# A change to a kernel

A Trainium2 kernel in raw Bass. Each change is traced through the code before it is run; then its result is given, and at the end why.

## The inputs

The reference program's inputs, by name, type and shape:

~~~text
L0_attn_x: float32 [2, 1024, 128]
L0_attn_w_qkv: float32 [384, 128]
L0_attn_w_out: float32 [128, 128]
L0_attn_b_out: float32 [128]
L0_ffn_Wg: float32 [128, 8]
L0_ffn_w1: float32 [128, 512]
L0_ffn_w2: float32 [512, 128]
L1_attn_in_proj_w: float32 [512, 128]
L1_attn_in_proj_b: float32 [512]
L1_attn_conv_w: float32 [256, 1, 4]
L1_attn_conv_b: float32 [256]
L1_attn_x_proj_w: float32 [40, 256]
L1_attn_dt_proj_w: float32 [256, 8]
L1_attn_dt_proj_b: float32 [256]
L1_attn_A_log: float32 [256, 16]
L1_attn_D_param: float32 [256]
L1_attn_out_proj_w: float32 [128, 256]
L1_attn_out_proj_b: float32 [128]
L1_ffn_w_up: float32 [512, 128]
L1_ffn_w_down: float32 [128, 512]
~~~

## The kernel

This version passes the check below. Parts that the changes do not touch are left out, as marked.

~~~python
from contextlib import ExitStack
import concourse.bass as bass
from concourse import mybir
F32 = mybir.dt.float32
BF16 = mybir.dt.bfloat16
ALU = mybir.AluOpType
ACT = mybir.ActivationFunctionType
AX = mybir.AxisListType
P = 128
CH = 512
TPC = CH // P
LN_EPS = 1e-5
RMS_EPS = 1e-8
F32_EPS = 1.1920928955078125e-07
MASKED = -1.0e30
FREE = 2
def macaron_kernel(nc, x_in, w_qkvT, w_outT, b_out, Wg, w1, w2, in_wT, in_b, conv_w, conv_b,
                   xp_wT, dt_wT, dt_b, A_log, D_param, op_wT, op_b, upT, downT, out):
    B, L, D = x_in.shape
    T = B * L
    NT = T // P
    NC = T // CH
    TPB = L // P
    E = Wg.shape[1]
    DFF = w1.shape[1]
    KB = DFF // P
    H, HD, WIN = 16, 8, 64
    JG = 4
    HPG = H // JG
    DI = in_wT.shape[1] // 2
    HV = DI // P
    DC = conv_w.shape[1]
    NS = A_log.shape[1]
    RK = dt_wT.shape[0]
# ... lines 35 to 37 left out
    with ExitStack() as ctx:
        def sb(name, shape, dt=F32):
            return ctx.enter_context(nc.sbuf_tensor(name, shape, dt))
        def sem(name):
            return ctx.enter_context(nc.semaphore(name))
# ... lines 43 to 58 left out
        alog = sb("alog", [P, HV * NS])
        aneg = sb("aneg", [P, HV * NS])
# ... lines 61 to 65 left out
        ones = sb("ones", [P, P])
# ... lines 67 to 80 left out
        rr = sb("rr", [P, TPC])
        nscale = sb("nscale", [P, TPC])
        xn = sb("xn", [P, CH])
        xT = sb("xT", [P, CH])
        hT = sb("hT", [P, KB, CH])
        hsq = sb("hsq", [P, KB, CH])
        top = sb("top", [P, TPC, 8])
        topd = sb("topd", [P, TPC, 8])
        tope = sb("tope", [P, TPC, 8])
        gz = sb("gz", [P, 8, TPC])
        g12 = sb("g12", [P, TPC, 2])
        gn = sb("gn", [P, TPC, 2])
        gs = sb("gs", [P, TPC])
        aw = sb("aw", [P, DFF])
        asum = sb("asum", [P, 2])
        thr = sb("thr", [P, 4])
# ... lines 97 to 124 left out
        bank = [ctx.enter_context(nc.psum_tensor(f"bank{i}", [P, 512], F32)) for i in range(4)]
        bk45 = ctx.enter_context(nc.psum_tensor("bk45", [P, 1024], F32))
        bk67 = ctx.enter_context(nc.psum_tensor("bk67", [P, 1024], F32))
        psT, psD = bk45[:, 0:512], bk45[:, 512:1024]
        psG, psQ = bk67[:, 0:512], bk67[:, 512:1024]
        w_in = sem("w_in")
        x_inp = sem("x_inp")
# ... lines 132 to 136 left out
        set_pe = sem("set_pe")
        set_act = sem("set_act")
        set_dve = sem("set_dve")
        set_dve_step = sem("set_dve_step")
        out_done = sem("out_done")
        def layer_norm_semaphores(name, ternary=False):
            return {
                "stats": sem(name + "_stats"),
# ... lines 145 to 149 left out
                "xpose": sem(name + "_xpose"),
            }
        class Ffn:
            def __init__(self, name, ternary, w_up, w_down, func):
                self.ternary, self.w_up, self.w_down, self.func = ternary, w_up, w_down, func
                self.ln = layer_norm_semaphores(name, ternary)
                self.xn, self.xpose = self.ln["xn"], self.ln["xpose"]
                self.xT = sem(name + "_xT")
                self.up = sem(name + "_up")
                self.h = sem(name + "_h")
                self.gstep = sem(name + "_gstep")
                self.down = sem(name + "_down")
                self.xupd = sem(name + "_xupd")
                if ternary:
                    self.hsq = sem(name + "_hsq")
                    self.ssq = sem(name + "_ssq")
                    self.gsum = sem(name + "_gsum")
                    self.rms = sem(name + "_rms")
                else:
                    self.logit = sem(name + "_logit")
                    self.topd = sem(name + "_topd")
                    self.tope = sem(name + "_tope")
                    self.scale = sem(name + "_scale")
        moe0 = Ffn("moe0", False, w1s, w2s, ACT.Relu)
        moe1 = Ffn("moe1", False, w1s, w2s, ACT.Relu)
        ter0 = Ffn("ter0", True, wup, wdn, ACT.Gelu)
        ter1 = Ffn("ter1", True, wup, wdn, ACT.Gelu)
        at = {k: sem("at_" + k) for k in (
            "xw", "xsh", "qkv", "qk", "v", "s", "max", "nmax", "exp",
            "rden", "p", "pt", "pts", "pvg", "pv", "cx", "op", "xupd", "ksh")} | layer_norm_semaphores("at")
        m1 = {k: sem("m1_" + k) for k in (
            "xT", "proj", "xb", "cstep", "conv", "u", "g")} | layer_norm_semaphores("m1")
        m2 = {k: sem("m2_" + k) for k in (
            "xp", "s3step", "r3", "xd", "dt", "ea", "eb", "ln", "dstep", "delta",
# ... lines 184 to 188 left out
        def xs(tok0, n):
            return x[:, bass.ds(tok0, n)]
        carried = [0]
        def carry_wait_vector():
            carried[0] += 1
            nc.vector.tensor_copy(carrier[:, carried[0]:carried[0] + 1], half[:, 0:1])
        def stepper(eng, s, base):
            count = [0]
            def link(ins):
                count[0] += 1
                ins.then_inc(s, 1)
                eng.wait_ge(s, base + count[0])
            return link
        LN_DVE = {False: 1, True: 4}
        def ln_stats(dve, r, idx, tok0, nt, ternary):
            link = stepper(dve, r["ln_step"], idx * LN_DVE[ternary])
            for i in range(nt):
                last = nc.vector.bn_stats(stats[:, i, :], xs(tok0 + i * D, D))
            link(last)
            carry_wait_vector()
            for i in range(nt):
                last = nc.vector.bn_aggr(mv[:, i, :], stats[:, i, :])
            last.then_inc(r["stats"], 1)
        def ln_apply(dve, r, idx, tok0, nt, ternary):
            dve.wait_ge(r["rstd"], idx + 1)
            scale = powers[:, 0:nt]
            if ternary:
                link = stepper(dve, r["ln_step"], idx * LN_DVE[ternary] + 1)
                link(nc.vector.tensor_tensor(rr[:, 0:nt], powers[:, TPC:TPC + nt], powers[:, 0:nt], ALU.mult))
                carry_wait_vector()
                nc.vector.tensor_scalar(rr[:, 0:nt], rr[:, 0:nt], RMS_EPS, None, ALU.add).then_inc(r["ln_step"], 1)
                dve.wait_ge(r["ln_step"], idx * LN_DVE[ternary] + 3)
                nc.vector.reciprocal(sd[:, 0:nt], rr[:, 0:nt]).then_inc(r["ln_step"], 1)
                dve.wait_ge(r["ln_step"], idx * LN_DVE[ternary] + 4)
                scale = nscale[:, 0:nt]
                nc.vector.tensor_tensor(scale, powers[:, 0:nt], sd[:, 0:nt], ALU.mult).then_inc(r["nscale"], 1)
                dve.wait_ge(r["nscale"], idx + 1)
            if not isinstance(idx, int) or idx > 0:
                dve.wait_ge(r["xpose"], idx)
            for i in range(nt):
                last = nc.vector.tensor_scalar(xn[:, i * D:(i + 1) * D], xs(tok0 + i * D, D), mv[:, i, 0:1],
                                               scale[:, i:i + 1], ALU.subtract, ALU.mult)
            last.then_inc(r["xn"], 1)
        def ln_pool(pool, r, idx, nt, ternary):
            pool.wait_ge(r["stats"], idx + 1)
            last = nc.gpsimd.tensor_tensor(veps[:, 0:nt], mv[:, 0:nt, 1], lneps[:, 0:nt], ALU.add)
            n = nt
            if ternary:
                last = nc.gpsimd.tensor_tensor(veps[:, TPC:2 * TPC], mv[:, :, 1], zeros[:, 0:TPC], ALU.add)
                n = 2 * TPC
            last.then_inc(r["veps"], 1)
            pool.wait_ge(r["veps"], idx + 1)
            nc.gpsimd.tensor_tensor(powers[:, 0:n], veps[:, 0:n], lnpow[:, 0:n], ALU.pow).then_inc(r["rstd"], 1)
        def ffn_vector(dve, f, before, count):
            dve.wait_ge(before, count)
            def gate(c):
                link = stepper(dve, f.gstep, c * 8)
                dve.wait_ge(f.logit, c + 1)
                carry_wait_vector()
                for i in range(TPC):
                    last = nc.vector.max(top[:, i, :], psG[:, i * 8:(i + 1) * 8])
                link(last)
                nc.vector.tensor_tensor(topd[:, :, :], top[:, :, :], top[:, :, 0:1].to_broadcast([P, TPC, 8]),
                                        ALU.subtract).then_inc(f.topd, 1)
                dve.wait_ge(f.tope, c + 1)
                link(nc.vector.tensor_reduce(gz[:, 0, :], tope[:, :, :], AX.X, ALU.add))
                link(nc.vector.reciprocal(gz[:, 1, :], gz[:, 0, :]))
                link(nc.vector.tensor_tensor(g12[:, :, :], tope[:, :, 0:2],
                                             gz[:, 1, :].rearrange("p (i o) -> p i o", o=1).to_broadcast([P, TPC, 2]),
                                             ALU.mult))
                link(nc.vector.tensor_tensor(gz[:, 2, :], g12[:, :, 0], g12[:, :, 1], ALU.add))
                link(nc.vector.tensor_scalar(gz[:, 3, :], gz[:, 2, :], F32_EPS, 2.0, ALU.max, ALU.mult))
                link(nc.vector.reciprocal(gz[:, 4, :], gz[:, 3, :]))
                link(nc.vector.tensor_tensor(gn[:, :, :], g12[:, :, :],
                                             gz[:, 4, :].rearrange("p (i o) -> p i o", o=1).to_broadcast([P, TPC, 2]),
                                             ALU.mult))
                nc.vector.tensor_tensor(gs[:, :], gn[:, :, 0], gn[:, :, 1], ALU.add).then_inc(f.scale, 1)
            def rms(c):
                link = stepper(dve, f.gstep, c * 2)
                dve.wait_ge(f.ssq, c + 1 + FREE)
                nc.vector.tensor_scalar(gz[:, 0, :], psG[:, 0:TPC], 1.0 / DFF, None, ALU.mult).then_inc(f.gsum, 1)
                dve.wait_ge(f.rms, c + 1)
                link(nc.vector.tensor_scalar(gz[:, 2, :], gz[:, 1, :], RMS_EPS, 2.0, ALU.add, ALU.mult))
                link(nc.vector.reciprocal(gs[:, :], gz[:, 2, :]))
            def update(c):
                dve.wait_ge(f.down, c + 1)
                if not f.ternary:
                    dve.wait_ge(f.scale, c + 1)
                for i in range(TPC):
                    at_ = c * CH + i * D
                    last = nc.vector.scalar_tensor_tensor(out=xs(at_, D), in0=psD[:, i * D:(i + 1) * D],
                                                          scalar=gs[:, i:i + 1], in1=xs(at_, D),
                                                          op0=ALU.mult, op1=ALU.add)
                last.then_inc(f.xupd, 1)
            side = rms if f.ternary else gate
            t_ = f.ternary
            ln_stats(dve, f.ln, 0, 0, TPC, t_)
            ln_apply(dve, f.ln, 0, 0, TPC, t_)
            ln_stats(dve, f.ln, 1, CH, TPC, t_)
            with dve.Fori(0, NC - 2) as c:
                ln_apply(dve, f.ln, c + 1, c * CH + CH, TPC, t_)
                ln_stats(dve, f.ln, c + 2, c * CH + 2 * CH, TPC, t_)
                side(c)
                update(c)
            ln_apply(dve, f.ln, NC - 1, (NC - 1) * CH, TPC, t_)
            for c in range(NC - 2, NC):
                side(c)
                update(c)
        def ffn_pool(pool, f):
            def squares(c):
                for k in range(KB):
                    pool.wait_ge(f.h, c * KB + k + 1)
                    if not isinstance(c, int) or c > 0:
                        pool.wait_ge(f.ssq, c + FREE)
                    nc.gpsimd.tensor_tensor(hsq[:, k, :], hT[:, k, :], hT[:, k, :], ALU.mult).then_inc(f.hsq, 1)
            def root(c):
                pool.wait_ge(f.gsum, c + 1)
                nc.gpsimd.tensor_tensor(gz[:, 1, :], gz[:, 0, :], half[:, 0:TPC], ALU.pow).then_inc(f.rms, 1)
            ln_pool(pool, f.ln, 0, TPC, f.ternary)
            ln_pool(pool, f.ln, 1, TPC, f.ternary)
            with pool.Fori(0, NC - 2) as c:
                if f.ternary:
                    squares(c)
                ln_pool(pool, f.ln, c + 2, TPC, f.ternary)
                if f.ternary:
                    root(c)
            if f.ternary:
                for c in range(NC - 2, NC):
                    squares(c)
                    root(c)
        def transposes(pe, xn_s, xpose_s, xT_s, idx):
            pe.wait_ge(xn_s, idx + 1)
            if not isinstance(idx, int) or idx > 0:
                pe.wait_ge(xT_s, idx)
            for i in range(TPC):
                last = nc.tensor.transpose(psT[:, i * P:(i + 1) * P], xn[:, i * P:(i + 1) * P], ident[:, :])
            last.then_inc(xpose_s, 1)
        def ffn_tensor(pe, f):
            def up(c):
                pe.wait_ge(f.xT, c + 1)
                if not f.ternary:
                    if not isinstance(c, int) or c > 0:
                        pe.wait_ge(f.topd, c + FREE)
                    for i in range(TPC):
                        last = nc.tensor.matmul(psG[:, i * 8:(i + 1) * 8], xT[:, i * P:(i + 1) * P], wg[:, :],
                                                start=True, stop=True)
                    last.then_inc(f.logit, 1)
                for k in range(KB):
                    nc.tensor.matmul(bank[k][:, :], f.w_up[:, k * P:(k + 1) * P], xT[:, :],
                                     start=True, stop=True).then_inc(f.up, 1)
            def down(c):
                if not isinstance(c, int) or c > 0:
                    pe.wait_ge(f.xupd, c + FREE)
                for k in range(KB):
                    pe.wait_ge(f.h, c * KB + k + 1)
                    for i in range(TPC):
                        last = nc.tensor.matmul(psD[:, i * P:(i + 1) * P], hT[:, k, i * P:(i + 1) * P],
                                                f.w_down[:, k, :], start=(k == 0 and i == 0), stop=(k == KB - 1),
                                                skip_group_check=True)
                last.then_inc(f.down, 1)
                if f.ternary:
                    for k in range(KB):
                        pe.wait_ge(f.hsq, c * KB + k + 1)
                        for i in range(TPC):
                            last = nc.tensor.matmul(psG[:, i:i + 1], hsq[:, k, i * P:(i + 1) * P], ones[:, 0:1],
                                                    start=(k == 0 and i == 0), stop=(k == KB - 1),
                                                    skip_group_check=True)
                    last.then_inc(f.ssq, 1)
            transposes(pe, f.xn, f.xpose, f.xT, 0)
            with pe.Fori(0, NC - 1) as c:
                up(c)
                transposes(pe, f.xn, f.xpose, f.xT, c + 1)
                down(c)
            up(NC - 1)
            down(NC - 1)
        def copy_xT(act, xpose_s, xT_s, used_s, used, idx):
            act.wait_ge(xpose_s, idx + 1)
            if not isinstance(idx, int) or idx > 0:
                act.wait_ge(used_s, used)
            nc.scalar.copy(xT[:, :], psT).then_inc(xT_s, 1)
        def ffn_scalar(act, f):
            def hidden(c):
                for k in range(KB):
                    act.wait_ge(f.up, c * KB + k + 1)
                    nc.scalar.activation(hT[:, k, :], bank[k][:, :], f.func).then_inc(f.h, 1)
            def gate(c):
                act.wait_ge(f.topd, c + 1 + FREE)
                nc.scalar.activation(tope[:, :, :], topd[:, :, :], ACT.Exp).then_inc(f.tope, 1)
            if f.ternary:
                nc.scalar.preload_act_table(f.func)
            copy_xT(act, f.xpose, f.xT, f.up, 0, 0)
            with act.Fori(0, NC - 1) as c:
                hidden(c)
                copy_xT(act, f.xpose, f.xT, f.up, (c + 1) * KB, c + 1)
                if not f.ternary:
                    gate(c)
            hidden(NC - 1)
            if not f.ternary:
                gate(NC - 1)
        def is_tile(t):
            return not isinstance(t, int) or 0 <= t < NT
        def after(t):
            return not isinstance(t, int) or t >= 0
        def over_tiles(eng, body):
            body(0, 0)
            body(1, 1)
            with eng.Fori(0, NT // 2 - 2) as pair:
                for q in range(2):
                    body(pair * 2 + 2 + q, q)
            for t in range(NT - 2, NT + 2):
                body(t, t % 2)
        psX, psP = psQ[:, 0:P], psQ[:, P:2 * P]
        def attn_vector(dve):
            dve.wait_ge(moe0.xupd, NC + FREE)
            def context(t):
                dve.wait_ge(at["pv"], t + 1)
                nc.vector.tensor_copy(cxT[:, :], psD).then_inc(at["cx"], 1)
            def maxima(t, j):
                heads = slice(j * HPG, (j + 1) * HPG)
                dve.wait_ge(at["s"], t * JG + j + 1)
                nc.vector.tensor_reduce(smax[:, heads], bank[j][:, :].rearrange("p (a k) -> p a k", a=HPG),
                                        AX.X, ALU.max).then_inc(at["max"], 1)
                dve.wait_ge(at["max"], t * JG + j + 1)
                nc.vector.tensor_scalar(nmax[:, heads], smax[:, heads], -1.0, None, ALU.mult).then_inc(at["nmax"], 1)
            def sums(t, j):
                heads = slice(j * HPG, (j + 1) * HPG)
                dve.wait_ge(at["exp"], t * JG + j + 1)
                nc.vector.reciprocal(rden[:, heads], den[:, heads]).then_inc(at["rden"], 1)
            def copy_qk(t):
                dve.wait_ge(at["qkv"], t + 1)
                if after(t - 1):
                    dve.wait_ge(at["s"], t * JG)
                    nc.vector.tensor_copy(kT[:, 0:64], kT[:, P:P + 64]).then_inc(at["ksh"], 1)
                for a in range(HPG):
                    nc.vector.tensor_scalar(qm[:, a, :], psQ[:, 0:P], qmask[:, a:a + 1], None, ALU.mult)
                if after(t - 1):
                    dve.wait_ge(at["ksh"], t)
                nc.vector.tensor_copy(kT[:, 64:64 + P], psQ[:, P:2 * P]).then_inc(at["qk"], 1)
            def copy_v(t, q):
                if after(t - 2):
                    dve.wait_ge(at["pv"], t - 1)
                nc.vector.tensor_copy(va[:, q, :, :, 0:HD], psQ[:, 2 * P:4 * P].rearrange(
                    "p (s h e) -> p s h e", s=2, e=HD)).then_inc(at["v"], 1)
            def update(t):
                dve.wait_ge(at["op"], t + 1)
                nc.vector.tensor_tensor(xs(t * D, D), psP, xs(t * D, D), ALU.add).then_inc(at["xupd"], 1)
            def body(t, q):
                if after(t - 2):
                    context(t - 2)
                if is_tile(t + 1):
                    ln_stats(dve, at, t + 1, t * D + D, 1, False)
                if is_tile(t):
                    maxima(t, 0)
                if is_tile(t + 1):
                    ln_apply(dve, at, t + 1, t * D + D, 1, False)
                if is_tile(t):
                    maxima(t, 1)
                    sums(t, 0)
                if after(t - 2):
                    update(t - 2)
                if is_tile(t):
                    maxima(t, 2)
                    sums(t, 1)
                    maxima(t, 3)
                if is_tile(t + 1):
                    copy_qk(t + 1)
                if is_tile(t):
                    sums(t, 2)
                    sums(t, 3)
                if is_tile(t + 1):
                    copy_v(t + 1, 1 - q)
            ln_stats(dve, at, 0, 0, 1, False)
            ln_apply(dve, at, 0, 0, 1, False)
            dve.wait_ge(set_attn, 1)
            copy_qk(0)
            copy_v(0, 0)
            over_tiles(dve, body)
        def attn_pool(pool):
            ln_pool(pool, at, 0, 1, False)
            def tile(t):
                if is_tile(t + 1):
                    ln_pool(pool, at, t + 1, 1, False)
                for j in range(JG):
                    probs = ssub[:, j, :].rearrange("p (a k) -> p a k", a=HPG)
                    r = rden[:, j * HPG:(j + 1) * HPG].rearrange("p (a o) -> p a o", o=1).to_broadcast([P, HPG, P])
                    pool.wait_ge(at["rden"], t * JG + j + 1)
                    nc.gpsimd.tensor_tensor(probs, probs, r, ALU.mult).then_inc(at["p"], 1)
            with pool.Fori(0, NT - 1) as t:
                tile(t)
            tile(NT - 1)
        def attn_tensor(pe):
            psPT = [psT, psG]
            def bank_free(t):
                if after(t - 1):
                    pe.wait_ge(at["qk"], t)
                    pe.wait_ge(at["v"], t)
            def xpose(t):
                pe.wait_ge(at["xn"], t + 1)
                if after(t - 3):
                    pe.wait_ge(at["xupd"], t - 2)
                bank_free(t)
                nc.tensor.transpose(psX, xn[:, 0:P], ident[:, :]).then_inc(at["xpose"], 1)
            def qkv(t):
                pe.wait_ge(at["xw"], t + 1)
# ... lines 493 to 527 left out
            def values(t, q, j):
# ... lines 529 to 541 left out
                else:
                    last.then_inc(at["pvg"], 1)
            def body(t, q):
                if is_tile(t - 1):
                    prob_t(t - 1, 0)
                    prob_t(t - 1, 1)
                if is_tile(t):
                    scores(t, 0)
                if after(t - 2):
                    project(t - 2)
                if is_tile(t - 1):
                    values(t - 1, 1 - q, 0)
                    prob_t(t - 1, 2)
                    values(t - 1, 1 - q, 1)
                    prob_t(t - 1, 3)
                if is_tile(t + 1):
                    xpose(t + 1)
                if is_tile(t):
                    scores(t, 2)
                if is_tile(t + 1):
                    qkv(t + 1)
                if is_tile(t - 1):
                    values(t - 1, 1 - q, 2)
                    values(t - 1, 1 - q, 3)
            def project(t):
                pe.wait_ge(at["cx"], t + 1)
                bank_free(min(t + 3, NT) if isinstance(t, int) else t + 3)
                for j in range(JG):
                    nc.tensor.matmul(psP, cxT[:, j * P:(j + 1) * P], wo[:, j, :], start=(j == 0), stop=False)
                nc.tensor.matmul(psP, ones[0:1, :], bo[0:1, :], start=False, stop=True).then_inc(at["op"], 1)
            xpose(0)
            qkv(0)
            over_tiles(pe, body)
        def attn_scalar(act):
            psPT = [psT, psG]
            def copy_x(t):
                if not isinstance(t, int) or t > 0:
                    act.wait_ge(at["qkv"], t)
                    nc.scalar.copy(xw[:, 0:64], xw[:, P:P + 64]).then_inc(at["xsh"], 1)
                    act.wait_ge(at["xsh"], t)
                act.wait_ge(at["xpose"], t + 1)
                nc.scalar.copy(xw[:, 64:64 + P], psX).then_inc(at["xw"], 1)
            def probs(t, j):
                act.wait_ge(at["nmax"], t * JG + j + 1)
                if after(t - 1):
                    act.wait_ge(at["pt"], t * JG - JG + j + 1)
                for a in range(HPG):
                    h = j * HPG + a
                    last = nc.scalar.activation(ssub[:, j, a * P:(a + 1) * P], bank[j][:, a * P:(a + 1) * P],
                                                ACT.Exp, bias=nmax[:, h:h + 1], accum_out=den[:, h:h + 1])
                last.then_inc(at["exp"], 1)
            def probs_t(t, j):
                act.wait_ge(at["pt"], t * JG + j + 1)
                if j >= 2:
                    act.wait_ge(at["pvg"], t * (JG - 1) + j - 1)
                elif not isinstance(t, int) or t > 0:
                    act.wait_ge(at["pv"], t)
                nc.scalar.copy(pT[:, j % 2, :], psPT[j % 2]).then_inc(at["pts"], 1)
            def body(t, q):
                before, here, behind = is_tile(t - 1), is_tile(t), is_tile(t + 1)
                if before:
                    probs_t(t - 1, 0)
                    probs_t(t - 1, 1)
                if here:
                    probs(t, 0)
                if before:
                    probs_t(t - 1, 2)
                if here:
                    probs(t, 1)
                if before:
                    probs_t(t - 1, 3)
                if behind:
                    copy_x(t + 1)
                if here:
                    probs(t, 2)
                if here:
                    probs(t, 3)
            copy_x(0)
            over_tiles(act, body)
        CPB = L // CH
        PROJ = 2 * HV
        def ssm1_vector(dve):
            dve.wait_ge(ter0.xupd, NC + FREE)
            def ln(c):
                ln_stats(dve, m1, c, c * CH, TPC, False)
                ln_apply(dve, m1, c, c * CH, TPC, False)
            def conv(c, r):
                link = stepper(dve, m1["cstep"], c * (DC - 1))
                dve.wait_ge(m1["xb"], (c + 1) * HV + FREE)
                if not isinstance(c, int) or c > 0:
                    dve.wait_ge(m1["u"], c + FREE)
                for k in range(DC):
                    for h in range(HV):
                        src = xb[:, r, h, k:k + CH]
                        if k == 0:
                            last = nc.vector.tensor_scalar(cacc[:, h, :], src, cw[:, h, k:k + 1], cb[:, h:h + 1],
                                                           ALU.mult, ALU.add)
                        else:
                            last = nc.vector.scalar_tensor_tensor(out=cacc[:, h, :], in0=src, scalar=cw[:, h, k:k + 1],
                                                                  in1=cacc[:, h, :], op0=ALU.mult, op1=ALU.add)
                    if k < DC - 1:
                        link(last)
                last.then_inc(m1["conv"], 1)
            ln(0)
            with dve.Fori(0, B - 1) as b:
                for r in range(CPB):
                    ln(b * CPB + r + 1)
                    conv(b * CPB + r, r)
            c0 = (B - 1) * CPB
            for r in range(CPB):
                if r < CPB - 1:
                    ln(c0 + r + 1)
                conv(c0 + r, r)
        def ssm1_pool(pool):
            with pool.Fori(0, NC) as c:
                ln_pool(pool, m1, c, TPC, False)
        def ssm1_tensor(pe):
            def proj(c):
                pe.wait_ge(m1["xT"], c + 1)
                if not isinstance(c, int) or c > 0:
                    pe.wait_ge(m1["xb"], c * HV + FREE)
                    pe.wait_ge(m1["g"], c + FREE)
                for k in range(PROJ):
                    nc.tensor.matmul(bank[k][:, :], win[:, k * P:(k + 1) * P], xT[:, :],
                                     start=True, stop=True).then_inc(m1["proj"], 1)
            transposes(pe, m1["xn"], m1["xpose"], m1["xT"], 0)
            with pe.Fori(0, NC - 1) as c:
                proj(c)
                transposes(pe, m1["xn"], m1["xpose"], m1["xT"], c + 1)
            proj(NC - 1)
        def ssm1_scalar(act):
            def chunk(c, r, last):
                if r > 0:
                    act.wait_ge(m1["xb"], c * HV + FREE)
                    for h in range(HV):
                        i = nc.scalar.copy(xb[:, r, h, 0:DC - 1], xb[:, r - 1, h, CH:CH + DC - 1])
                for h in range(HV):
                    act.wait_ge(m1["proj"], c * PROJ + h + 1)
                    nc.scalar.activation(xb[:, r, h, DC - 1:], bank[h][:, :], ACT.Identity,
                                         bias=bin_[:, h:h + 1]).then_inc(m1["xb"], 1)
                act.wait_ge(m1["proj"], (c + 1) * PROJ)
                for h in range(HV):
                    i = nc.scalar.activation(g[:, h, bass.ds(c * CH, CH)], bank[HV + h][:, :], ACT.Silu,
                                             bias=bin_[:, HV + h:HV + h + 1])
                i.then_inc(m1["g"], 1)
                if not last:
                    copy_xT(act, m1["xpose"], m1["xT"], m1["proj"], (c + 1) * PROJ, c + 1)
                act.wait_ge(m1["conv"], c + 1)
                for h in range(HV):
                    i = nc.scalar.activation(u[:, h, bass.ds(c * CH, CH)], cacc[:, h, :], ACT.Silu)
                i.then_inc(m1["u"], 1)
            nc.scalar.preload_act_table(ACT.Silu)
            copy_xT(act, m1["xpose"], m1["xT"], m1["proj"], 0, 0)
# ... lines 695 to 699 left out
        def ssm2_vector(dve):
            with dve.Fori(0, B) as b:
# ... lines 702 to 716 left out
                link(nc.vector.tensor_scalar(ea[:, :, :], eb[:, :, :], 1.0, -1.0, ALU.add, ALU.add))
                dve.wait_ge(m2["ln"], b + 1)
                link(nc.vector.tensor_tensor(delta[:, :, :], delta[:, :, :], du[:, :, :], ALU.add))
                link(nc.vector.tensor_tensor(eb[:, :, :], eb[:, :, :], ea[:, :, :], ALU.subtract))
                link(nc.vector.tensor_tensor(delta[:, :, :], delta[:, :, :], eb[:, :, :], ALU.add))
                nc.vector.tensor_tensor(du[:, :, :], delta[:, :, :], u[:, :, bass.ds(b * L, L)],
                                        ALU.mult).then_inc(m2["delta"], 1)
                dve.wait_ge(m2["delta"], b + 1)
                carry_wait_vector()
                with dve.Fori(0, NS // 2) as pair:
                    for q in range(2):
# ... lines 728 to 733 left out
                        for h in range(HV):
# ... lines 735 to 737 left out
                            nc.vector.tensor_tensor_scan(hst[q][:, h, :], dA[q][:, h, :], dBu[:, h, :], 0.0,
                                                         ALU.mult, ALU.add).then_inc(scanned[h], 1)
                for h in range(HV):
                    dve.wait_ge(reduced[h], (b + 1) * NS + FREE)
# ... lines 742 to 745 left out
                dve.wait_ge(m2["op"], b + 1)
                nc.vector.tensor_tensor(xs(b * L, L), bk45[:, :], xs(b * L, L), ALU.add).then_inc(m2["xupd"], 1)
        def ssm2_pool(pool):
            with pool.Fori(0, B) as b:
                with pool.Fori(0, NS // 2) as pair:
                    for q in range(2):
                        k = b * NS + pair * 2 + q
                        pool.wait_ge(m2["Cs"], k + 1 + FREE)
                        for h in range(HV):
                            pool.wait_ge(scanned[h], k + 1 + FREE)
                            pool.wait_ge(reduced[h], k + FREE)
                            nc.gpsimd.tensor_tensor(hC[:, h, :], hst[q][:, h, :], Cs[:, q, :], ALU.mult
                                                    ).then_inc(hC_done[h], 1)
        def ssm2_tensor(pe):
            pe.wait_ge(m1["u"], NC + FREE)
            with pe.Fori(0, B) as b:
                pe.wait_ge(m2["xupd"], b + FREE)
                for r in range(CPB):
                    for h in range(HV):
# ... lines 765 to 818 left out
        def ssm2_scalar(act):
            nc.scalar.preload_act_table_set("natural_log_exp_and_others")
            with act.Fori(0, B) as b:
# ... lines 822 to 830 left out
                act.wait_ge(m2["ea"], b + 1)
                nc.scalar.activation(eb[:, :, :], ea[:, :, :], ACT.Exp, scale=-1.0).then_inc(m2["eb"], 1)
                act.wait_ge(m2["eb"], b + 1)
                nc.scalar.activation(du[:, :, :], eb[:, :, :], ACT.Ln, bias=1.0).then_inc(m2["ln"], 1)
                act.wait_ge(m2["delta"], b + 1)
                with act.Fori(0, NS // 2) as pair:
                    for q in range(2):
                        n = pair * 2 + q
                        k = b * NS + n
                        for h in range(HV):
                            act.wait_ge(scanned[h], k - 1 + FREE)
                            nc.scalar.activation(dA[q][:, h, :], delta[:, h, :], ACT.Exp,
                                                 scale=aneg[:, bass.ds(n + h * NS, 1)]).then_inc(dA_done[h], 1)
                        act.wait_ge(m2["C"], k + 1)
                        for h in range(HV):
                            act.wait_ge(hC_done[h], k - 1 + FREE)
                        nc.scalar.copy(Cs[:, q, :], bk67[:, :]).then_inc(m2["Cs"], 1)
        def weights_vector(dve):
            dve.wait_ge(w_in, 16 * len(loads))
            link = stepper(dve, set_dve_step, 0)
            nc.vector.tensor_reduce(asum[:, 0:1], wup[:, :], AX.X, ALU.add, apply_absolute_value=True)
            link(nc.vector.tensor_reduce(asum[:, 1:2], wdn[:, :, :], AX.XY, ALU.add, apply_absolute_value=True))
            dve.wait_ge(set_act, 1)
            nc.vector.tensor_scalar(aneg[:, :], aneg[:, :], -1.0, None, ALU.mult)
            for h in range(HV):
                nc.vector.tensor_scalar(diagD[:, h, :], ident[:, :], dpar[:, h:h + 1], None, ALU.mult)
            dve.wait_ge(set_pe, 1)
            nc.vector.tensor_scalar(thr[:, 0:2], psG[:, 0:2], 0.5 / (DFF * D), None, ALU.mult)
            link(nc.vector.tensor_scalar(thr[:, 2:4], psG[:, 0:2], -0.5 / (DFF * D), None, ALU.mult))
            for i, w in enumerate((wup[:, :], wdn[:, :, :].rearrange("p k n -> p (k n)"))):
                link(nc.vector.tensor_scalar(aw[:, :], w, thr[:, i:i + 1], None, ALU.is_gt))
                link(nc.vector.scalar_tensor_tensor(out=w, in0=w, scalar=thr[:, 2 + i:3 + i], in1=aw[:, :],
                                                    op0=ALU.is_lt, op1=ALU.subtract))
                last = nc.vector.tensor_scalar(w, w, -1.0, None, ALU.mult)
            last.then_inc(set_dve, 1)
        credited = [m1["xb"], m1["u"], m1["g"], m2["xupd"], m2["mul"], m2["Cs"]] + scanned + hC_done + reduced
# ... lines 867 to 871 left out
        loads = [
            (wqkv[:, :], w_qkvT), (bo[:, :], b_out.rearrange("(o n) -> o n", o=1)),
            (wup[:, :], upT), (wdn[:, :, :], downT.rearrange("(k p) n -> p k n", p=P)),
            (win[:, :], in_wT), (bin_[:, :], in_b),
            (cw[:, :, :], conv_w.rearrange("(h p) k -> p h k", p=P)), (cb[:, :], conv_b),
            (wdt[KS3:KS3 + RK, :], dt_wT), (bdt[:, :], dt_b),
# ... lines 878 to 890 left out
        def _(sp):
            for c in range(NC):
                sp.dma_start(x[:, c * CH:(c + 1) * CH].rearrange("p (t d) -> p t d", d=D),
                             x_src[:, c * TPC:(c + 1) * TPC, :]).then_inc(x_inp, 16)
            sp.wait_ge(set_pool, 1)
            for dst, src in loads:
                sp.dma_start(dst, src).then_inc(w_in, 16)
            for s in credited:
                sp.sem_inc(s, FREE)
            for c in range(NC):
                sp.wait_ge(ter1.xupd, c + 1 + FREE)
                sp.dma_start(x_dst[:, c * TPC:(c + 1) * TPC, :],
                             x[:, c * CH:(c + 1) * CH].rearrange("p (t d) -> p t d", d=D)).then_inc(out_done, 16)
            sp.wait_ge(out_done, 16 * NC)
        @block.gpsimd
        def _(pool):
            link = stepper(pool, set_pool_step, 0)
            def select(t, op, fill, base, pattern, mult):
                link(nc.gpsimd.affine_select(out=t, in_=t, compare_op=op, fill=fill, base=base, pattern=pattern,
                                             channel_multiplier=mult))
            link(nc.gpsimd.memset(lnpow[:, 0:TPC], -0.5))
            link(nc.gpsimd.memset(lnpow[:, TPC:], 0.5))
            link(nc.gpsimd.memset(half[:, :], 0.5))
            link(nc.gpsimd.memset(lneps[:, :], LN_EPS))
            link(nc.gpsimd.memset(zeros[:, :], 0.0))
            link(nc.gpsimd.memset(ident[:, :], 0.0))
            select(ident[:, :], ALU.not_equal, 1.0, 0, [[-1, P]], 1)
            link(nc.gpsimd.memset(wo[:, :, :], 0.0))
            nc.gpsimd.memset(ones[:, :], 1.0).then_inc(set_pool, 1)
            ffn_pool(pool, moe0)
            link(nc.gpsimd.memset(identb[:, :], 0.0))
            select(identb[:, :], ALU.not_equal, 1.0, 0, [[-1, P]], 1)
            link(nc.gpsimd.memset(qmask[:, :], HD ** -0.5))
            for j in range(JG):
                select(qmask[32 * j:32 * j + 32, :], ALU.is_ge, 0.0, 0, [[-HD, HPG]], 1)
            for j in range(JG):
                select(qmask[32 * j:32 * j + 32, :], ALU.is_ge, 0.0, HD - 1, [[HD, HPG]], -1)
            link(nc.gpsimd.memset(mask[:, :, :], 0.0))
            for s in range(2):
                select(mask[64 * s:64 * s + 64, :, :], ALU.is_gt, MASKED, 0, [[0, NT], [1, P]], -1)
            for s in range(2):
                select(mask[64 * s:64 * s + 64, :, :], ALU.is_ge, MASKED, 64, [[0, NT], [-1, P]], 1)
            for b in range(B):
                link(nc.gpsimd.memset(mask[0:64, b * TPB, 0:64], MASKED))
            link(nc.gpsimd.memset(xw[:, :], 0.0))
            link(nc.gpsimd.memset(kT[:, :], 0.0))
            nc.gpsimd.memset(va[:, :, :, :, :], 1.0).then_inc(set_attn, 1)
            attn_pool(pool)
            link(nc.gpsimd.memset(xb[:, :, :, :], 0.0))
            link(nc.gpsimd.memset(sel[:, :, :], 0.0))
            for r in range(2):
                select(sel[:, :, :], ALU.not_equal, 1.0, -2 * NS * r, [[-1, 2 * NS], [0, P]], 1)
            nc.gpsimd.affine_select(out=sel[:, :, :], in_=sel[:, :, :], compare_op=ALU.not_equal, fill=1.0,
                                    base=-4 * NS, pattern=[[-1, 2 * NS], [0, P]],
                                    channel_multiplier=1).then_inc(set_ssm, 1)
            ffn_pool(pool, moe1)
            ffn_pool(pool, ter0)
            ssm1_pool(pool)
            ssm2_pool(pool)
            ffn_pool(pool, ter1)
        @block.scalar
        def _(act):
            for dst, src in first_loads:
                act.dma_start(dst, src).then_inc(w_moe, 16)
            act.preload_act_table(ACT.Exp)
            ffn_scalar(act, moe0)
            act.wait_ge(w_in, 16 * len(loads))
            nc.scalar.activation(aneg[:, :], alog[:, :], ACT.Exp).then_inc(set_act, 1)
            act.wait_ge(set_attn, 1)
            attn_scalar(act)
            ffn_scalar(act, moe1)
            ffn_scalar(act, ter0)
            act.wait_ge(set_ssm, 1)
            ssm1_scalar(act)
            ssm2_scalar(act)
            ffn_scalar(act, ter1)
        @block.vector
        def _(dve):
            dve.wait_ge(set_pool, 1)
            ffn_vector(dve, moe0, x_inp, 16 * NC)
            weights_vector(dve)
            attn_vector(dve)
            ffn_vector(dve, moe1, at["xupd"], NT)
            ffn_vector(dve, ter0, moe1.xupd, NC + FREE)
            ssm1_vector(dve)
            ssm2_vector(dve)
            ffn_vector(dve, ter1, m2["xupd"], B + FREE)
        @block.tensor
        def _(pe):
            pe.wait_ge(w_moe, 16 * len(first_loads))
            pe.wait_ge(set_pool, 1)
            ffn_tensor(pe, moe0)
            pe.wait_ge(set_dve_step, 1)
            nc.tensor.matmul(psG[:, 0:2], ones[:, :], asum[:, :], start=True, stop=True).then_inc(set_pe, 1)
            pe.wait_ge(set_dve, 1)
            pe.wait_ge(w_in, 16 * len(loads))
            pe.wait_ge(set_attn, 1)
            attn_tensor(pe)
            ffn_tensor(pe, moe1)
            ffn_tensor(pe, ter0)
            pe.wait_ge(set_ssm, 1)
            ssm1_tensor(pe)
            ssm2_tensor(pe)
            ffn_tensor(pe, ter1)
def kernel(**inputs):
# ... lines 996 to 999 left out
    def turned(name):
        return _np.ascontiguousarray(_np.asarray(inputs[name]).T)
    def plain(name):
        return _np.ascontiguousarray(inputs[name])
    def columns(name):
        return _np.ascontiguousarray(_np.asarray(inputs[name]).reshape(-1, P).T)
# ... lines 1006 to 1018 left out
    args = [nc.dram_tensor(f"in_{n}_dram", a.shape, _mybir.dt.from_np(a.dtype), kind="ExternalInput").ap()
            for n, a in ins]
    x0 = ins[0][1]
    args.append(nc.dram_tensor("out_dram", x0.shape, _mybir.dt.from_np(x0.dtype), kind="ExternalOutput").ap())
# ... lines 1023 to 1026 left out
~~~

## The check

Each version is built for the chip and then run in the instruction-level simulator with its race detector on. The run must end, and the outputs must be finite and agree with the reference within bounds. A version can fail by a data race, a semaphore race, a deadlock, NaN or inf, wrong values, a read of memory that it has not written, or a refusal by the build. The simulator fills memory that was never written with NaN and refuses most reads of bytes that still belong to an earlier tile.

## Change 1, to the kernel above

~~~diff
--- before.py
+++ after.py
@@ -84,6 +84,7 @@
         xT = sb("xT", [P, CH])
         hT = sb("hT", [P, KB, CH])
         hsq = sb("hsq", [P, KB, CH])
+        hsum = sb("hsum", [P, CH])
         top = sb("top", [P, TPC, 8])
         topd = sb("topd", [P, TPC, 8])
         tope = sb("tope", [P, TPC, 8])
@@ -162,6 +163,7 @@
                 self.xupd = sem(name + "_xupd")
                 if ternary:
                     self.hsq = sem(name + "_hsq")
+                    self.hsum = sem(name + "_hsum")
                     self.ssq = sem(name + "_ssq")
                     self.gsum = sem(name + "_gsum")
                     self.rms = sem(name + "_rms")
@@ -239,8 +241,10 @@
             last.then_inc(r["veps"], 1)
             pool.wait_ge(r["veps"], idx + 1)
             nc.gpsimd.tensor_tensor(powers[:, 0:n], veps[:, 0:n], lnpow[:, 0:n], ALU.pow).then_inc(r["rstd"], 1)
-        def ffn_vector(dve, f, before, count):
-            dve.wait_ge(before, count)
+        def ffn_start(dve, f):
+            ln_stats(dve, f.ln, 0, 0, TPC, f.ternary)
+            ln_apply(dve, f.ln, 0, 0, TPC, f.ternary)
+        def ffn_vector(dve, f, middle, start_next):
             def gate(c):
                 link = stepper(dve, f.gstep, c * 8)
                 dve.wait_ge(f.logit, c + 1)
@@ -265,6 +269,9 @@
                 nc.vector.tensor_tensor(gs[:, :], gn[:, :, 0], gn[:, :, 1], ALU.add).then_inc(f.scale, 1)
             def rms(c):
                 link = stepper(dve, f.gstep, c * 2)
+                dve.wait_ge(f.hsq, c * KB + KB)
+                nc.vector.tensor_reduce(hsum[:, :], hsq[:, :, :].rearrange("p k n -> p n k"), AX.X, ALU.add
+                                        ).then_inc(f.hsum, 1)
                 dve.wait_ge(f.ssq, c + 1 + FREE)
                 nc.vector.tensor_scalar(gz[:, 0, :], psG[:, 0:TPC], 1.0 / DFF, None, ALU.mult).then_inc(f.gsum, 1)
                 dve.wait_ge(f.rms, c + 1)
@@ -282,8 +289,6 @@
                 last.then_inc(f.xupd, 1)
             side = rms if f.ternary else gate
             t_ = f.ternary
-            ln_stats(dve, f.ln, 0, 0, TPC, t_)
-            ln_apply(dve, f.ln, 0, 0, TPC, t_)
             ln_stats(dve, f.ln, 1, CH, TPC, t_)
             with dve.Fori(0, NC - 2) as c:
                 ln_apply(dve, f.ln, c + 1, c * CH + CH, TPC, t_)
@@ -291,10 +296,17 @@
                 side(c)
                 update(c)
             ln_apply(dve, f.ln, NC - 1, (NC - 1) * CH, TPC, t_)
-            for c in range(NC - 2, NC):
-                side(c)
-                update(c)
-        def ffn_pool(pool, f):
+            side(NC - 2)
+            update(NC - 2)
+            if start_next:
+                dve.wait_ge(f.xupd, NC - 1 + FREE)
+                dve.wait_ge(f.xpose, NC)
+                start_next(dve)
+            if middle:
+                middle(dve)
+            side(NC - 1)
+            update(NC - 1)
+        def ffn_pool(pool, f, start_next=None):
             def squares(c):
                 for k in range(KB):
                     pool.wait_ge(f.h, c * KB + k + 1)
@@ -313,9 +325,12 @@
                 if f.ternary:
                     root(c)
             if f.ternary:
-                for c in range(NC - 2, NC):
-                    squares(c)
-                    root(c)
+                squares(NC - 2)
+                root(NC - 2)
+                if start_next:
+                    start_next(pool)
+                squares(NC - 1)
+                root(NC - 1)
         def transposes(pe, xn_s, xpose_s, xT_s, idx):
             pe.wait_ge(xn_s, idx + 1)
             if not isinstance(idx, int) or idx > 0:
@@ -323,7 +338,7 @@
             for i in range(TPC):
                 last = nc.tensor.transpose(psT[:, i * P:(i + 1) * P], xn[:, i * P:(i + 1) * P], ident[:, :])
             last.then_inc(xpose_s, 1)
-        def ffn_tensor(pe, f):
+        def ffn_tensor(pe, f, middle=None):
             def up(c):
                 pe.wait_ge(f.xT, c + 1)
                 if not f.ternary:
@@ -347,12 +362,10 @@
                                                 skip_group_check=True)
                 last.then_inc(f.down, 1)
                 if f.ternary:
-                    for k in range(KB):
-                        pe.wait_ge(f.hsq, c * KB + k + 1)
-                        for i in range(TPC):
-                            last = nc.tensor.matmul(psG[:, i:i + 1], hsq[:, k, i * P:(i + 1) * P], ones[:, 0:1],
-                                                    start=(k == 0 and i == 0), stop=(k == KB - 1),
-                                                    skip_group_check=True)
+                    pe.wait_ge(f.hsum, c + 1)
+                    for i in range(TPC):
+                        last = nc.tensor.matmul(psG[:, i:i + 1], hsum[:, i * P:(i + 1) * P], ones[:, 0:1],
+                                                start=True, stop=True)
                     last.then_inc(f.ssq, 1)
             transposes(pe, f.xn, f.xpose, f.xT, 0)
             with pe.Fori(0, NC - 1) as c:
@@ -360,13 +373,15 @@
                 transposes(pe, f.xn, f.xpose, f.xT, c + 1)
                 down(c)
             up(NC - 1)
+            if middle:
+                middle(pe)
             down(NC - 1)
         def copy_xT(act, xpose_s, xT_s, used_s, used, idx):
             act.wait_ge(xpose_s, idx + 1)
             if not isinstance(idx, int) or idx > 0:
                 act.wait_ge(used_s, used)
             nc.scalar.copy(xT[:, :], psT).then_inc(xT_s, 1)
-        def ffn_scalar(act, f):
+        def ffn_scalar(act, f, middle=None):
             def hidden(c):
                 for k in range(KB):
                     act.wait_ge(f.up, c * KB + k + 1)
@@ -382,6 +397,8 @@
                 copy_xT(act, f.xpose, f.xT, f.up, (c + 1) * KB, c + 1)
                 if not f.ternary:
                     gate(c)
+            if middle:
+                middle(act)
             hidden(NC - 1)
             if not f.ternary:
                 gate(NC - 1)
@@ -389,16 +406,23 @@
             return not isinstance(t, int) or 0 <= t < NT
         def after(t):
             return not isinstance(t, int) or t >= 0
-        def over_tiles(eng, body):
+        def over_tiles(eng, body, start_next=None):
             body(0, 0)
             body(1, 1)
             with eng.Fori(0, NT // 2 - 2) as pair:
                 for q in range(2):
                     body(pair * 2 + 2 + q, q)
             for t in range(NT - 2, NT + 2):
+                if t == NT and start_next:
+                    eng.wait_ge(at["xupd"], NT - 2)
+                    eng.wait_ge(at["xpose"], NT)
+                    start_next(eng)
                 body(t, t % 2)
         psX, psP = psQ[:, 0:P], psQ[:, P:2 * P]
-        def attn_vector(dve):
+        def attn_start(dve):
+            ln_stats(dve, at, 0, 0, 1, False)
+            ln_apply(dve, at, 0, 0, 1, False)
+        def attn_vector(dve, start_next):
             dve.wait_ge(moe0.xupd, NC + FREE)
             def context(t):
                 dve.wait_ge(at["pv"], t + 1)
@@ -457,12 +481,10 @@
                     sums(t, 3)
                 if is_tile(t + 1):
                     copy_v(t + 1, 1 - q)
-            ln_stats(dve, at, 0, 0, 1, False)
-            ln_apply(dve, at, 0, 0, 1, False)
             dve.wait_ge(set_attn, 1)
             copy_qk(0)
             copy_v(0, 0)
-            over_tiles(dve, body)
+            over_tiles(dve, body, start_next)
         def attn_pool(pool):
             ln_pool(pool, at, 0, 1, False)
             def tile(t):
@@ -620,11 +642,11 @@
             over_tiles(act, body)
         CPB = L // CH
         PROJ = 2 * HV
+        def ssm1_ln(dve, c):
+            ln_stats(dve, m1, c, c * CH, TPC, False)
+            ln_apply(dve, m1, c, c * CH, TPC, False)
         def ssm1_vector(dve):
             dve.wait_ge(ter0.xupd, NC + FREE)
-            def ln(c):
-                ln_stats(dve, m1, c, c * CH, TPC, False)
-                ln_apply(dve, m1, c, c * CH, TPC, False)
             def conv(c, r):
                 link = stepper(dve, m1["cstep"], c * (DC - 1))
                 dve.wait_ge(m1["xb"], (c + 1) * HV + FREE)
@@ -642,18 +664,17 @@
                     if k < DC - 1:
                         link(last)
                 last.then_inc(m1["conv"], 1)
-            ln(0)
             with dve.Fori(0, B - 1) as b:
                 for r in range(CPB):
-                    ln(b * CPB + r + 1)
+                    ssm1_ln(dve, b * CPB + r + 1)
                     conv(b * CPB + r, r)
             c0 = (B - 1) * CPB
             for r in range(CPB):
                 if r < CPB - 1:
-                    ln(c0 + r + 1)
+                    ssm1_ln(dve, c0 + r + 1)
                 conv(c0 + r, r)
         def ssm1_pool(pool):
-            with pool.Fori(0, NC) as c:
+            with pool.Fori(1, NC) as c:
                 ln_pool(pool, m1, c, TPC, False)
         def ssm1_tensor(pe):
             def proj(c):
@@ -845,6 +866,12 @@
                         for h in range(HV):
                             act.wait_ge(hC_done[h], k - 1 + FREE)
                         nc.scalar.copy(Cs[:, q, :], bk67[:, :]).then_inc(m2["Cs"], 1)
+        def weights_scalar(act):
+            act.wait_ge(w_in, 16 * len(loads))
+            nc.scalar.activation(aneg[:, :], alog[:, :], ACT.Exp).then_inc(set_act, 1)
+        def weights_tensor(pe):
+            pe.wait_ge(set_dve_step, 1)
+            nc.tensor.matmul(psQ[:, 0:2], ones[:, :], asum[:, :], start=True, stop=True).then_inc(set_pe, 1)
         def weights_vector(dve):
             dve.wait_ge(w_in, 16 * len(loads))
             link = stepper(dve, set_dve_step, 0)
@@ -855,8 +882,8 @@
             for h in range(HV):
                 nc.vector.tensor_scalar(diagD[:, h, :], ident[:, :], dpar[:, h:h + 1], None, ALU.mult)
             dve.wait_ge(set_pe, 1)
-            nc.vector.tensor_scalar(thr[:, 0:2], psG[:, 0:2], 0.5 / (DFF * D), None, ALU.mult)
-            link(nc.vector.tensor_scalar(thr[:, 2:4], psG[:, 0:2], -0.5 / (DFF * D), None, ALU.mult))
+            nc.vector.tensor_scalar(thr[:, 0:2], psQ[:, 0:2], 0.5 / (DFF * D), None, ALU.mult)
+            link(nc.vector.tensor_scalar(thr[:, 2:4], psQ[:, 0:2], -0.5 / (DFF * D), None, ALU.mult))
             for i, w in enumerate((wup[:, :], wdn[:, :, :].rearrange("p k n -> p (k n)"))):
                 link(nc.vector.tensor_scalar(aw[:, :], w, thr[:, i:i + 1], None, ALU.is_gt))
                 link(nc.vector.scalar_tensor_tensor(out=w, in0=w, scalar=thr[:, 2 + i:3 + i], in1=aw[:, :],
@@ -944,7 +971,7 @@
                                     base=-4 * NS, pattern=[[-1, 2 * NS], [0, P]],
                                     channel_multiplier=1).then_inc(set_ssm, 1)
             ffn_pool(pool, moe1)
-            ffn_pool(pool, ter0)
+            ffn_pool(pool, ter0, lambda e: ln_pool(e, m1, 0, TPC, False))
             ssm1_pool(pool)
             ssm2_pool(pool)
             ffn_pool(pool, ter1)
@@ -953,9 +980,7 @@
             for dst, src in first_loads:
                 act.dma_start(dst, src).then_inc(w_moe, 16)
             act.preload_act_table(ACT.Exp)
-            ffn_scalar(act, moe0)
-            act.wait_ge(w_in, 16 * len(loads))
-            nc.scalar.activation(aneg[:, :], alog[:, :], ACT.Exp).then_inc(set_act, 1)
+            ffn_scalar(act, moe0, weights_scalar)
             act.wait_ge(set_attn, 1)
             attn_scalar(act)
             ffn_scalar(act, moe1)
@@ -967,21 +992,24 @@
         @block.vector
         def _(dve):
             dve.wait_ge(set_pool, 1)
-            ffn_vector(dve, moe0, x_inp, 16 * NC)
-            weights_vector(dve)
-            attn_vector(dve)
-            ffn_vector(dve, moe1, at["xupd"], NT)
-            ffn_vector(dve, ter0, moe1.xupd, NC + FREE)
+            dve.wait_ge(x_inp, 16 * NC)
+            ffn_start(dve, moe0)
+            ffn_vector(dve, moe0, weights_vector, attn_start)
+            attn_vector(dve, lambda e: ffn_start(e, moe1))
+            dve.wait_ge(at["xupd"], NT)
+            ffn_vector(dve, moe1, None, lambda e: ffn_start(e, ter0))
+            dve.wait_ge(moe1.xupd, NC + FREE)
+            ffn_vector(dve, ter0, None, lambda e: ssm1_ln(e, 0))
             ssm1_vector(dve)
             ssm2_vector(dve)
-            ffn_vector(dve, ter1, m2["xupd"], B + FREE)
+            dve.wait_ge(m2["xupd"], B + FREE)
+            ffn_start(dve, ter1)
+            ffn_vector(dve, ter1, None, None)
         @block.tensor
         def _(pe):
             pe.wait_ge(w_moe, 16 * len(first_loads))
             pe.wait_ge(set_pool, 1)
-            ffn_tensor(pe, moe0)
-            pe.wait_ge(set_dve_step, 1)
-            nc.tensor.matmul(psG[:, 0:2], ones[:, :], asum[:, :], start=True, stop=True).then_inc(set_pe, 1)
+            ffn_tensor(pe, moe0, weights_tensor)
             pe.wait_ge(set_dve, 1)
             pe.wait_ge(w_in, 16 * len(loads))
             pe.wait_ge(set_attn, 1)
~~~

### Trace

**Step 1. The hunks in order.**
- `hsum`: new F32 SBUF tensor `[P, CH]`, 2 KiB per partition. New semaphore `hsum` in each ternary Ffn.
- `ffn_start`: LN stats and apply of chunk 0, taken out of `ffn_vector`; the opening wait moves to the callers.
- `rms`: waits `hsq`, reduces `hsq` into `hsum`, increments `f.hsum`.
- `ffn_vector` tail: side/update(NC-2), two waits, `start_next`, `middle`, side/update(NC-1). It touches `stats`, `mv`, `xn`, `powers`.
- `ffn_pool` tail: `start_next` between root(NC-2) and squares(NC-1).
- `down`: TPC matmuls from `hsum` into `psG` instead of KB*TPC from `hsq`.
- `middle` on PE (after up(NC-1)) and on ACT (before hidden(NC-1)).
- `over_tiles`: `start_next` before body(NT). `attn_vector` loses its first LN.
- `ssm1_ln` hoisted; `ssm1_pool` starts at 1.
- Threshold matmul: psG becomes psQ. Callers rewired.

**Step 2. Does the new sum hold?** `hsq[...].rearrange("p k n -> p n k")` reduced over X gives [P, 512], equal to `hsum`. F32 SBUF in and out is legal on the Vector engine. The wait is `f.hsq, c*KB + KB`: with KB=4, c=0 waits 4, c=1 waits 8, which is every square of the chunk. PE waits `f.hsum, c+1` before reading. Each matmul is complete in itself with `start=True, stop=True`. The Trainium skill's PSUM page says `first_mm` clears bits of the bank but not data, so earlier columns 0..i-1 keep their sums. Column i holds token block i, as before.

**Step 3. Are the reused buffers protected?** DVE rewrites `hsum` at c+1 only after its own `dve.wait_ge(f.ssq, c + 1 + FREE)` in rms(c), and `ssq` sits on the last matmul that read it. Pool rewrites `hsq` in squares(c+1) after `pool.wait_ge(f.ssq, c + FREE)` with its own c one higher; `ssq` follows `hsum`, which follows the DVE read. Removing the PE waits on `hsq` also touched `hT`: ACT hidden(c+1) must not overwrite it under Pool's squares(c). ACT waits `up` of c+1, issued on PE after down(c), which waited `hsum` c+1, which DVE gave after `hsq` (c+1)*KB. Closed.

**Step 4. Does a cycle appear in the ternary loop?** At c=0, PE does up(0), transposes(1) on `xn` 2 and down(0). DVE does ln_apply(1), ln_stats(2) and then rms(0). ln_apply(1) needs rstd 2, given by Pool's second prologue ln_pool. Pool squares(0) needs only `h` and the credit. Pool then serves ln_pool(2) and root(0). A middle trip c needs `rstd` c+2, produced by Pool in its trip c-1. At the end, DVE needs root(NC-2), which Pool issues before its own `start_next`. No circular wait.

**Step 5. The hoisted LN in `ffn_vector`.** DVE waits `f.xupd, NC - 1 + FREE` after update(NC-2); exactly NC-1 updates have been issued, so the value needs them and all of the credit. Chunk 0 of `x` is final. `f.xpose, NC` was incremented by transposes(NC-1), which precedes down(NC-2) on PE, so it is reachable. It frees `xn`, and through `xn` also the DVE reads of `mv` and `powers`. Pool's reads of `mv` precede `rstd`, already waited. Update(NC-1) later reads `gs` and chunk NC-1, neither touched by the LN.

**Step 6. Is Pool there for each early LN?**
- moe0: Pool leaves the non-ternary loop, does memsets and selects that wait only on their own links, then `attn_pool` begins with ln_pool(at, 0).
- moe1 starting ter0: Pool passes to ter0's first ln_pool. Its second waits for stats 2, which DVE gives after moe1.
- ter0 starting m1: Pool runs the lambda after root(NC-2), then squares(NC-1). `ssm1_pool` starts at 1, so index 0 is served once.
- attention starting moe1: Pool first needs `rden` up to NT*JG. body(NT-1) already issued sums(NT-1, 0..3), before the insertion at t == NT.

**Step 7. Attention tail.** body(NT-1) issues update(NT-3), making `at["xupd"]` NT-2, the value waited. Chunk 0 is tiles 0..3, final once NT-2 is at least 4, which holds for two or more batches at L=1024, the width of bk45. `at["xpose"]` NT comes from xpose(NT-1) in PE body(NT-2). The PE work waited for does not depend on this start, so no cycle.

**Step 8. Can PE now run too far ahead, since the next `xn` 1 arrives before the last update?** For moe1 to ter0, update(NC-1) reads `psD`. PE may run transposes(0) into `psT`: its last reader was ACT copy_xT(NC-1), closed by up(NC-1)'s `xT` wait. It may run up(0) into bank[k]: readers were hidden(NC-1), closed by down's `h` waits. Then transposes(1) waits `xn` 2, given only after `dve.wait_ge(moe1.xupd, NC + FREE)`. The write of `psD` in down(0) comes behind it. The credited `xupd` wait would not have closed this; the `xn` 2 wait does.

**Step 9. The same question elsewhere.** ter0 to m1: PE writes `psT` and bank[0..3] only; `psD` and `psG`, still read by DVE, are left alone, and ssm2 waits all `u`, behind conv and ter0.xupd. moe0 to attention: xpose(0) and qkv(0) write psQ only. Attention to moe1: `psD` is freed by project's `cx` wait. The wait bodies of `values` and `scores` are left out and are not changed; their data operands come from `pts`, `v` and `qk`, the last two behind moe0.xupd NC+FREE. ACT rewrites `xT` only after the last `up` count, thus after its readers.

**Step 10. The moved weight work.** After update(NC-2), DVE runs attn_start, then reduces `asum` and increments `set_dve_step`. PE has finished up(NC-1), whose `topd` wait NC-1+FREE is met by gate(NC-2), and runs the threshold matmul. ACT has passed gate(NC-2), waits `w_in`, and gives `set_act`. DVE gets `set_pe`; then side(NC-1) proceeds. No party waits on side(NC-1) first. psG holds the logits of up(NC-1) that gate(NC-1) has not read; the matmul now writes psQ, a separate bank, so they survive. DVE reads psQ before `set_dve`, and PE waits `set_dve` before xpose(0) writes psQ. The rewritten `wup`, `wdn` and `aneg` are not moe0 operands.

**Step 11. Counts and space.** `carry_wait_vector` is traced as often as before, among others for three LN stats per Ffn and three gates per non-ternary Ffn, so `carrier` columns do not grow. Two semaphores and 2 KiB are added; the totals cannot be formed because declarations are left out. Closures over `loads` resolve at call time, after its assignment.

**Step 12. Forecast.** No failure follows. The riskiest access is ter0's down(0) write of `psD` against moe1's update(NC-1), closed by `pe.wait_ge(xn_s, idx + 1)` with idx 1. The remaining doubt lies in unseen allocations and waits. The version is expected to pass.

Verdict before the run: it passes the check (chance of passing: 86 in 100).

### Result

The version passed the check.

## Why change 1 passed

A near version deadlocked:

~~~text
DeadlockException: Deadlock detected!
simulate(): machine quiescent with 52 timeline(s) still parked — deadlock:
  core 0 I-100: parked on SemWait { wait: SyncWait { sync_type: semaphore, id: 174, ant_name: Some("ter1_xupd"), wait_mode: sem_ge_imm, wait_value: Some(3), wait_reg: None }, receive_overhead_ns: 0 }
  core 0 I-1337: parked on SemWait { wait: SyncWait { sync_type: semaphore, id: 108, ant_name: Some("set_act"), wait_mode: sem_ge_imm, wait_value: Some(1), wait_reg: None }, receive_overhead_ns: 7 }
[cut]
~~~

From that version to this one:

~~~diff
--- before.py
+++ after.py
@@ -297,6 +297,4 @@
                 update(c)
             ln_apply(dve, f.ln, NC - 1, (NC - 1) * CH, TPC, t_)
-            if middle:
-                middle(dve)
             side(NC - 2)
             update(NC - 2)
@@ -305,7 +303,9 @@
                 dve.wait_ge(f.xpose, NC)
                 start_next(dve)
+            if middle:
+                middle(dve)
             side(NC - 1)
             update(NC - 1)
-        def ffn_pool(pool, f):
+        def ffn_pool(pool, f, start_next=None):
             def squares(c):
                 for k in range(KB):
@@ -326,7 +326,10 @@
                     root(c)
             if f.ternary:
-                for c in range(NC - 2, NC):
-                    squares(c)
-                    root(c)
+                squares(NC - 2)
+                root(NC - 2)
+                if start_next:
+                    start_next(pool)
+                squares(NC - 1)
+                root(NC - 1)
         def transposes(pe, xn_s, xpose_s, xT_s, idx):
             pe.wait_ge(xn_s, idx + 1)
@@ -370,7 +373,7 @@
                 transposes(pe, f.xn, f.xpose, f.xT, c + 1)
                 down(c)
+            up(NC - 1)
             if middle:
                 middle(pe)
-            up(NC - 1)
             down(NC - 1)
         def copy_xT(act, xpose_s, xT_s, used_s, used, idx):
@@ -672,5 +675,5 @@
                 conv(c0 + r, r)
         def ssm1_pool(pool):
-            with pool.Fori(0, NC) as c:
+            with pool.Fori(1, NC) as c:
                 ln_pool(pool, m1, c, TPC, False)
         def ssm1_tensor(pe):
@@ -969,5 +972,5 @@
                                     channel_multiplier=1).then_inc(set_ssm, 1)
             ffn_pool(pool, moe1)
-            ffn_pool(pool, ter0)
+            ffn_pool(pool, ter0, lambda e: ln_pool(e, m1, 0, TPC, False))
             ssm1_pool(pool)
             ssm2_pool(pool)
~~~

The easiest place to break is moe0's tail. `weights_vector` holds `dve.wait_ge(set_act, 1)`. ACT gives `set_act` in `weights_scalar`, after its loop, whose last trip runs gate(NC-2) and waits `f.topd` for NC-1+FREE. Only DVE's side(NC-2) supplies that increment.

This version calls `middle(dve)` after side(NC-2), update(NC-2) and the early LN, so ACT can reach `weights_scalar`. The near version called it before `side(NC - 2)`: DVE waited for ACT and ACT for DVE. Its message shows I-1337 parked on `set_act` for 1. The ACT partner on `topd` is likely among the cut lines. I-100 on `ter1_xupd` for 3 is the output wait, 0+1+2, a consequence.

The Pool hunks break a second cycle. DVE's early `ssm1_ln(e, 0)` needs `m1` rstd 1 before rms(NC-1), while Pool's root(NC-1) needs `f.gsum` from that rms. The lambda puts Pool's index 0 after root(NC-2), and `pool.Fori(1, NC)` keeps it from being served twice. The near run stopped in moe0, so that cycle was not run.

The deciding rule comes from the code: program order per engine plus each wait's producer must form no cycle.

On a chip. No chip run of this version is shown, and a pass in the simulator leaves that open.

The trace in hindsight. The forecast was right. Step 10 decided it, by placing DVE's weight work after update(NC-2) and noting "ACT has passed gate(NC-2)"; steps 4 and 6 closed the Pool order before m1. Step 9 rested partly on left-out bodies (`qkv`, `scores`, `values`), and step 11 could not form the space total. The build and run settle that the allocations fit and that no race or deadlock was reported with the hidden waits in place.

To carry over. When work is hoisted into another phase's tail, check for each wait in it that the engine giving the increment can reach it without anything the waiting engine issues later; do so for every engine whose order moved.
